# Pacing of the first half's layer-0 row scatter on the GpSimd DMA queue

A Trainium2 kernel in raw Bass, reviewed for correctness before it was run.

## The reference

~~~python
import numpy as np
import jax
import jax.numpy as jnp
def _softmax(x, axis=-1):
    return jax.nn.softmax(x, axis=axis)
def _gelu(x):
    return jax.nn.gelu(x, approximate=True)
def _silu(x):
    return jax.nn.silu(x)
def _sigmoid(x):
    return jax.nn.sigmoid(x)
def _layernorm(x, axis=-1, eps=1e-05):
    m = jnp.mean(x, axis=axis, keepdims=True)
    v = jnp.var(x, axis=axis, keepdims=True)
    return (x - m) / jnp.sqrt(v + eps)
def _scatter_add(tgt, idx, src, axis=0):
    return tgt.at[idx].add(src)
def _segment_sum(src, seg, n):
    return jax.ops.segment_sum(src, seg, n)
kernel_name = 'mk_adj_ffn_d2_adj_r2_99be3e'
def setup_inputs(seed: int=0):
    np.random.seed(seed)
    _w = jnp.asarray
    def _rec_inputs():
        import jax
        import jax.numpy as jnp
        _gk = jax.random.key(seed)
        x = -0.0003929 + 0.9999 * jax.random.normal(jax.random.fold_in(_gk, 1), (32, 256, 128), jnp.float32)
        _a = jax.random.bernoulli(jax.random.fold_in(_gk, 2), 0.0078125, (256, 256))
        _af = _a.astype(jnp.float32)
        _af = _af / jnp.maximum(_af.sum(-1, keepdims=True), 1.0)
        adj = _af
        return (x, adj)
    x, adj = _rec_inputs()
    def _L0_gnn_setup():
        import jax, jax.numpy as jnp
        import numpy as np
        B, N, D = (128, 256, 128)
        def _make_adj(k):
            a = jax.random.uniform(k, (N, N), dtype=jnp.float32)
            mask = (jax.random.uniform(jax.random.fold_in(k, 1), (N, N)) < 4.0 / N).astype(jnp.float32)
            a = a * mask
            return a / (a.sum(axis=1, keepdims=True) + 1e-08)
        key = jax.random.key(seed)
        ks = jax.random.split(key, 8)
        x = jax.random.normal(ks[0], (B, N, D), dtype=jnp.float32)
        adj_in = _make_adj(ks[1])
        adj_out = _make_adj(ks[2])
        bias_in = jax.random.normal(ks[3], (N, D), dtype=jnp.float32) * 0.02
        bias_out = jax.random.normal(ks[4], (N, D), dtype=jnp.float32) * 0.02
        gate_w_in = jax.random.normal(ks[5], (D, 1), dtype=jnp.float32) * 0.02
        gate_b_in = jnp.zeros((N, 1), dtype=jnp.float32)
        gate_w_out = jax.random.normal(ks[6], (D, 1), dtype=jnp.float32) * 0.02
        gate_b_out = jnp.zeros((N, 1), dtype=jnp.float32)
        loop_gate = jax.random.normal(ks[7], (D, 1), dtype=jnp.float32) * 0.02
        return {'x': x, 'adj_in': adj_in, 'adj_out': adj_out, 'bias_in': bias_in, 'bias_out': bias_out, 'gate_w_in': gate_w_in, 'gate_b_in': gate_b_in, 'gate_w_out': gate_w_out, 'gate_b_out': gate_b_out, 'loop_gate': loop_gate}
    _L0_gnn_all = _L0_gnn_setup()
    _L0_gnn_in = {k: v for k, v in _L0_gnn_all.items() if k in ('bias_in', 'bias_out', 'gate_w_in', 'gate_b_in', 'gate_w_out', 'gate_b_out', 'loop_gate')}
    del _L0_gnn_all
    def _L0_ffn_setup():
        import jax, jax.numpy as jnp
        import numpy as np
        C = 128
        HID = 512
        E = 8
        TEMP = 1.0
        key = jax.random.key(seed)
        ks = jax.random.split(key, 7)
        x = jax.random.normal(ks[0], (8, 8192, C), dtype=jnp.float32)
        W1 = jax.random.normal(ks[1], (C, HID), dtype=jnp.float32) * 0.02
        b1 = jnp.zeros((HID,), dtype=jnp.float32)
        Wg = jax.random.normal(ks[2], (HID, E), dtype=jnp.float32) * 0.02
        bg = jnp.zeros((E,), dtype=jnp.float32)
        Wd = jax.random.normal(ks[3], (E, HID, C), dtype=jnp.float32) * 0.02
        bd = jnp.zeros((E, C), dtype=jnp.float32)
        return {'x': x, 'W1': W1, 'b1': b1, 'Wg': Wg, 'bg': bg, 'Wd': Wd, 'bd': bd}
    _L0_ffn_all = _L0_ffn_setup()
    _L0_ffn_in = {k: v for k, v in _L0_ffn_all.items() if k in ('W1', 'b1', 'Wg', 'bg', 'Wd', 'bd')}
    del _L0_ffn_all
    def _L1_gnn_setup():
        import jax, jax.numpy as jnp
        import numpy as np
        B, T, D, H = (64, 1024, 128, 128)
        MAX_SKIP = 4
        def _lstm_last(Wih, Whh, bih, bhh, xs):
            N, _, Hd = xs.shape
            bias = bih + bhh
            def step(carry, x_t):
                h, c = carry
                g = x_t @ Wih.T + h @ Whh.T + bias
                i, f, gg, o = jnp.split(g, 4, axis=-1)
                c = jax.nn.sigmoid(f) * c + jax.nn.sigmoid(i) * jnp.tanh(gg)
                h = jax.nn.sigmoid(o) * jnp.tanh(c)
                return ((h, c), None)
            init = (jnp.zeros((N, Hd), xs.dtype), jnp.zeros((N, Hd), xs.dtype))
            (h_last, _), _ = jax.lax.scan(step, init, jnp.swapaxes(xs, 0, 1))
            return h_last
        key = jax.random.key(seed)
        ks = jax.random.split(key, 8)
        s = 0.05
        x = jax.random.normal(ks[0], (B, T, D), jnp.float32)
        adj = jax.random.uniform(ks[1], (T, T), jnp.float32) / T
        Wg0 = jax.random.normal(ks[2], (D, H), jnp.float32) * s
        bg0 = jnp.zeros((H,), jnp.float32)
        Wg1 = jax.random.normal(ks[3], (H, H), jnp.float32) * s
        bg1 = jnp.zeros((H,), jnp.float32)
        Wih = jax.random.normal(ks[4], (MAX_SKIP, 4 * H, H), jnp.float32) * s
        Whh = jax.random.normal(ks[5], (MAX_SKIP, 4 * H, H), jnp.float32) * s
        bih = jax.random.normal(ks[6], (MAX_SKIP, 4 * H), jnp.float32) * s
        bhh = jax.random.normal(ks[7], (MAX_SKIP, 4 * H), jnp.float32) * s
        return dict(x=x, adj=adj, Wg0=Wg0, bg0=bg0, Wg1=Wg1, bg1=bg1, Wih=Wih, Whh=Whh, bih=bih, bhh=bhh)
    _L1_gnn_all = _L1_gnn_setup()
    _L1_gnn_in = {k: v for k, v in _L1_gnn_all.items() if k in ('Wg0', 'bg0', 'Wg1', 'bg1', 'Wih', 'Whh', 'bih', 'bhh')}
    del _L1_gnn_all
    def _L1_ffn_setup():
        import jax, jax.numpy as jnp
        import numpy as np
        N_EXPERTS = 8
        TOP_K = 2
        key = jax.random.key(seed)
        ks = jax.random.split(key, 5)
        B, T, C, E, H = (8, 1024, 128, 8, 341)
        scale = 1.0 / np.sqrt(C)
        return {'x': jax.random.normal(ks[0], (B, T, C), dtype=jnp.float32), 'router_w': jax.random.normal(ks[1], (E, C), dtype=jnp.float32) * scale, 'w1': jax.random.normal(ks[2], (E, H, C), dtype=jnp.float32) * scale, 'w2': jax.random.normal(ks[3], (E, C, H), dtype=jnp.float32) * (1.0 / np.sqrt(H)), 'w3': jax.random.normal(ks[4], (E, H, C), dtype=jnp.float32) * scale}
    _L1_ffn_all = _L1_ffn_setup()
    _L1_ffn_in = {k: v for k, v in _L1_ffn_all.items() if k in ('router_w', 'w1', 'w2', 'w3')}
    del _L1_ffn_all
    return {'x': x, 'adj': adj, 'L0_gnn_bias_in': _L0_gnn_in['bias_in'], 'L0_gnn_bias_out': _L0_gnn_in['bias_out'], 'L0_gnn_gate_w_in': _L0_gnn_in['gate_w_in'], 'L0_gnn_gate_b_in': _L0_gnn_in['gate_b_in'], 'L0_gnn_gate_w_out': _L0_gnn_in['gate_w_out'], 'L0_gnn_gate_b_out': _L0_gnn_in['gate_b_out'], 'L0_gnn_loop_gate': _L0_gnn_in['loop_gate'], 'L0_ffn_W1': _L0_ffn_in['W1'], 'L0_ffn_b1': _L0_ffn_in['b1'], 'L0_ffn_Wg': _L0_ffn_in['Wg'], 'L0_ffn_bg': _L0_ffn_in['bg'], 'L0_ffn_Wd': _L0_ffn_in['Wd'], 'L0_ffn_bd': _L0_ffn_in['bd'], 'L1_gnn_Wg0': _L1_gnn_in['Wg0'], 'L1_gnn_bg0': _L1_gnn_in['bg0'], 'L1_gnn_Wg1': _L1_gnn_in['Wg1'], 'L1_gnn_bg1': _L1_gnn_in['bg1'], 'L1_gnn_Wih': _L1_gnn_in['Wih'], 'L1_gnn_Whh': _L1_gnn_in['Whh'], 'L1_gnn_bih': _L1_gnn_in['bih'], 'L1_gnn_bhh': _L1_gnn_in['bhh'], 'L1_ffn_router_w': _L1_ffn_in['router_w'], 'L1_ffn_w1': _L1_ffn_in['w1'], 'L1_ffn_w2': _L1_ffn_in['w2'], 'L1_ffn_w3': _L1_ffn_in['w3']}
def reference(x, adj, L0_gnn_bias_in, L0_gnn_bias_out, L0_gnn_gate_w_in, L0_gnn_gate_b_in, L0_gnn_gate_w_out, L0_gnn_gate_b_out, L0_gnn_loop_gate, L0_ffn_W1, L0_ffn_b1, L0_ffn_Wg, L0_ffn_bg, L0_ffn_Wd, L0_ffn_bd, L1_gnn_Wg0, L1_gnn_bg0, L1_gnn_Wg1, L1_gnn_bg1, L1_gnn_Wih, L1_gnn_Whh, L1_gnn_bih, L1_gnn_bhh, L1_ffn_router_w, L1_ffn_w1, L1_ffn_w2, L1_ffn_w3):
    import jax
    import jax.numpy as jnp
    def _L0_gnn_ref(x, adj_in, adj_out, bias_in, bias_out, gate_w_in, gate_b_in, gate_w_out, gate_b_out, loop_gate):
        import jax, jax.numpy as jnp
        import numpy as np
        B, N, D = (128, 256, 128)
        def _make_adj(k):
            a = jax.random.uniform(k, (N, N), dtype=jnp.float32)
            mask = (jax.random.uniform(jax.random.fold_in(k, 1), (N, N)) < 4.0 / N).astype(jnp.float32)
            a = a * mask
            return a / (a.sum(axis=1, keepdims=True) + 1e-08)
        msg_in = (jnp.einsum('nm,bmd->bnd', adj_in, x) + bias_in) * jax.nn.sigmoid(x @ gate_w_in + gate_b_in)
        msg_out = (jnp.einsum('nm,bmd->bnd', adj_out, x) + bias_out) * jax.nn.sigmoid(x @ gate_w_out + gate_b_out)
        msg_loop = x * jax.nn.sigmoid(x @ loop_gate)
        return jax.nn.relu(msg_in + msg_out + msg_loop)
    def _L0_ffn_ref(x, W1, b1, Wg, bg, Wd, bd):
        import jax, jax.numpy as jnp
        import numpy as np
        C = 128
        HID = 512
        E = 8
        TEMP = 1.0
        orig_shape = x.shape
        xf = x.reshape(-1, orig_shape[-1])
        H = jax.nn.gelu(xf @ W1 + b1, approximate=False)
        probs = jax.nn.softmax((H @ Wg + bg) / TEMP, axis=-1)
        assign = jnp.argmax(probs, axis=-1)
        out = jnp.zeros_like(xf)
        for e in range(Wd.shape[0]):
            y = H @ Wd[e] + bd[e]
            sel = (assign == e)[:, None]
            out = out + jnp.where(sel, probs[:, e:e + 1] * y, 0.0)
        return out.reshape(orig_shape)
    def _L1_gnn_ref(x, adj, Wg0, bg0, Wg1, bg1, Wih, Whh, bih, bhh):
        import jax, jax.numpy as jnp
        import numpy as np
        B, T, D, H = (64, 1024, 128, 128)
        MAX_SKIP = 4
        def _lstm_last(Wih, Whh, bih, bhh, xs):
            N, _, Hd = xs.shape
            bias = bih + bhh
            def step(carry, x_t):
                h, c = carry
                g = x_t @ Wih.T + h @ Whh.T + bias
                i, f, gg, o = jnp.split(g, 4, axis=-1)
                c = jax.nn.sigmoid(f) * c + jax.nn.sigmoid(i) * jnp.tanh(gg)
                h = jax.nn.sigmoid(o) * jnp.tanh(c)
                return ((h, c), None)
            init = (jnp.zeros((N, Hd), xs.dtype), jnp.zeros((N, Hd), xs.dtype))
            (h_last, _), _ = jax.lax.scan(step, init, jnp.swapaxes(xs, 0, 1))
            return h_last
        h = jax.nn.relu(jnp.einsum('ts,bsh->bth', adj, x @ Wg0 + bg0))
        h = jax.nn.relu(jnp.einsum('ts,bsh->bth', adj, h @ Wg1 + bg1))
        Bv, Tv, Hd = h.shape
        for p in range(1, MAX_SKIP + 1):
            nw = Tv // p
            wins = h[:, :nw * p, :].reshape(Bv * nw, p, Hd)
            last = _lstm_last(Wih[p - 1], Whh[p - 1], bih[p - 1], bhh[p - 1], wins)
            idx = jnp.arange(nw) * p + (p - 1)
            h = h.at[:, idx, :].set(last.reshape(Bv, nw, Hd))
        return h
    def _L1_ffn_ref(x, router_w, w1, w2, w3):
        import jax, jax.numpy as jnp
        import numpy as np
        N_EXPERTS = 8
        TOP_K = 2
        B, T, C = x.shape
        flat = x.reshape(-1, C)
        logits = flat @ router_w.T
        probs = jax.nn.softmax(logits, axis=-1)
        topk_probs, topk_idx = jax.lax.top_k(probs, TOP_K)
        topk_probs = topk_probs / (jnp.sum(topk_probs, axis=-1, keepdims=True) + 1e-09)
        onehot = jax.nn.one_hot(topk_idx, N_EXPERTS, dtype=flat.dtype)
        gates = jnp.einsum('nk,nke->ne', topk_probs, onehot)
        h1 = jnp.einsum('nc,ehc->neh', flat, w1)
        h3 = jnp.einsum('nc,ehc->neh', flat, w3)
        h = jax.nn.silu(h1) * h3
        y = jnp.einsum('neh,ech->nec', h, w2)
        out = jnp.einsum('ne,nec->nc', gates, y)
        return out.reshape(B, T, C)
    x = x + _L0_gnn_ref(_layernorm(x, axis=-1), adj, adj, L0_gnn_bias_in, L0_gnn_bias_out, L0_gnn_gate_w_in, L0_gnn_gate_b_in, L0_gnn_gate_w_out, L0_gnn_gate_b_out, L0_gnn_loop_gate)
    x = x + _L0_ffn_ref(_layernorm(x, axis=-1), L0_ffn_W1, L0_ffn_b1, L0_ffn_Wg, L0_ffn_bg, L0_ffn_Wd, L0_ffn_bd)
    x = x + _L1_gnn_ref(_layernorm(x, axis=-1), adj, L1_gnn_Wg0, L1_gnn_bg0, L1_gnn_Wg1, L1_gnn_bg1, L1_gnn_Wih, L1_gnn_Whh, L1_gnn_bih, L1_gnn_bhh)
    x = x + _L1_ffn_ref(_layernorm(x, axis=-1), L1_ffn_router_w, L1_ffn_w1, L1_ffn_w2, L1_ffn_w3)
    return x
_drawn_inputs = setup_inputs
def setup_inputs(seed=0):
    import zlib
    import numpy as np
    out = dict(_drawn_inputs(seed))
    spreads = {'L0_gnn_gate_b_in': (0.0, 0.422),
     'L0_gnn_gate_b_out': (0.0, 0.38),
     'L0_ffn_b1': (0.0, 0.44),
     'L0_ffn_bg': (0.0, 0.1),
     'L0_ffn_bd': (0.0, 0.298),
     'L1_gnn_bg0': (0.0, 0.8),
     'L1_gnn_bg1': (0.0, 0.694)}
    factors = {'L0_gnn_bias_in': 3.59,
     'L0_gnn_bias_out': 3.659,
     'L0_ffn_W1': 2.837,
     'L0_ffn_Wg': 2.819,
     'L0_ffn_Wd': 3.15,
     'L1_gnn_Wg0': 5.395,
     'L1_gnn_Wg1': 4.782,
     'L1_gnn_Wih': 3.279,
     'L1_gnn_Whh': 7.125}
    for name, (base, spread) in spreads.items():
        noise = np.random.default_rng([zlib.crc32(name.encode()), seed]).standard_normal(out[name].shape)
        drawn = base * np.exp(spread * noise) if base else spread * noise
        out[name] = jnp.asarray(drawn.astype(out[name].dtype))
    for name, factor in factors.items():
        out[name] = (out[name] * factor).astype(out[name].dtype)
    return out
~~~

## The kernel before

This version passed the check below.

Parts that the change does not touch are left out, as marked.

~~~python
from contextlib import ExitStack, contextmanager
import concourse.bass as bass
from concourse import mybir
P = 128
F32 = mybir.dt.float32
I32 = mybir.dt.int32
U32 = mybir.dt.uint32
ALU = mybir.AluOpType
ACT = mybir.ActivationFunctionType
AX_X = mybir.AxisListType.X
PE_ENGINE = mybir.EngineType.PE
DVE_ENGINE = mybir.EngineType.DVE
SP_ENGINE = mybir.EngineType.SP
LN_EPS = 1e-5
RSQRT_MAGIC = 0x5F3759DF
TOPK_EPS = 1e-9
BANK = 512
QUAD = 32
def bcast(ap, axis, n):
    v = ap.unsqueeze(axis)
    shape = list(v.shape)
    shape[axis] = n
# ... lines 23 to 35 left out
def build(nc, x, adj_t, bias_io, gate_w, gate_b, w1, b1, wg, bg, wd, bd, g0_w, g0_b, g1_w, g1_b, wih_t, whh_t, bih, bhh,
          router_t, up_t, down_t, out):
    TOK, D = x.shape
    NTILE = TOK // P
    N = adj_t.shape[0]
    MC = N // P
    E = router_t.shape[1]
    HID = w1.shape[1]
    KH = HID // P
    UP = up_t.shape[2] // 2
    KU = -(-UP // P)
    HC = UP // KU
    MAX_SKIP = wih_t.shape[0]
    GATES = 4
    assert D == P and E == 8 and MC == 2 and MAX_SKIP == 4 and HC * KU == UP
    HALVES = 2
    NH = NTILE // HALVES
    NSLOT0 = -(-(NH + E - 1) // 4) * 4
    NSLOT1 = -(-(2 * NH + E - 1) // 8) * 8
    with ExitStack() as ctx:
        def sb(name, shape, dt=F32):
            return ctx.enter_context(nc.sbuf_tensor("sb_" + name, shape, dt))
        def sem(name):
            return ctx.enter_context(nc.semaphore(name))
        DR = D + 4
        sorted_in = [nc.dram_tensor(f"sorted_in{h}", [NSLOT0 * P, D], F32, kind="Internal").ap() for h in range(HALVES)]
        sorted_out = [nc.dram_tensor(f"sorted_out{h}", [NSLOT0 * P, D], F32, kind="Internal").ap() for h in range(HALVES)]
        expert_in = [nc.dram_tensor(f"expert_in{h}", [NSLOT1 * P, DR], F32, kind="Internal").ap() for h in range(HALVES)]
        PADS = HALVES * NSLOT1 * P
        expert_out = nc.dram_tensor("expert_out", [PADS + 2 * TOK, D], F32, kind="Internal").ap()
        X = sb("X", [P, NTILE, D])
# ... lines 67 to 69 left out
        XN = R1[:, :].rearrange("p (t d) -> p t d", d=D)
        XR = R1[:, 0:NH * DR].rearrange("p (t d) -> p t d", d=DR)
        xn = [sb(f"xn{u}", [P, 8, D]) for u in range(2)]
        XS = sb("XS", [P, 2 * 8 * DR])
# ... lines 74 to 92 left out
        BIG = sb("BIG", [P, 4 * 2 * UP + E * KU * D])
# ... lines 94 to 107 left out
        ST = sb("ST", [P, NTILE, 6])
        MEAN = sb("MEAN", [P, NTILE])
        RSTD = sb("RSTD", [P, NTILE])
# ... lines 111 to 114 left out
        LG = sb("LG", [P, NTILE, E])
        NMR = sb("NMR", [P, NTILE])
        GT = sb("GT", [P, NTILE])
# ... lines 118 to 122 left out
        bank = [ctx.enter_context(nc.psum_tensor(f"bank{i}", [P, BANK], F32)) for i in range(8)]
# ... lines 124 to 133 left out
        NX = 8
# ... lines 135 to 158 left out
        WA_ALL, WB_ALL, W_ALL = 16 * len(loads_a), 16 * len(loads_b), 16 * len(loads_w)
        NA = NTILE // 8
# ... lines 161 to 165 left out
        LN_BATCHES = ((0, 1), (1, 4), (4, 8))
        GATE_BATCHES = ((0, 1), (1, 4), (4, 6), (6, 8))
# ... lines 168 to 176 left out
        ZW = 8 * D
# ... lines 178 to 193 left out
        NG = NTILE // 4
        Ht = [view(R2, u * KH * BANK, KH, BANK) for u in range(2)]
        EH = E * NH
# ... lines 197 to 211 left out
        def flat(v):
            return v.rearrange("p e t -> p (e t)")
        s_scat = {l: [sem(f"{'bd'[l]}_scattered{h}") for h in range(HALVES)] for l in range(2)}
        s_gath = [sem(f"b_gathered{i}") for i in range(NX)]
        b2_in = [sem("b2_in0"), sem("b2_in1")]
# ... lines 217 to 226 left out
        F = R2
        WK = NH * P
# ... lines 229 to 245 left out
        RING = 8
# ... lines 247 to 254 left out
        NF = NH // 8
# ... lines 256 to 259 left out
        GH = NH // MC
# ... lines 261 to 270 left out
        NL = len(lstm_steps)
        assert all(cw * GH <= BANK for p, t, s, w0, cw in lstm_steps)
        SCATTER_STEP = 8
# ... lines 274 to 296 left out
                        body(2 * h + (mid + j), h + (mid + j) // 2, (mid + j) % 2, False, False)
            for g in range(mid + 2 * n, end):
                body(g, g // 2, g % 2, False, g == end - 1 and not more)
        def run_pairs(eng, first, end, body):
            at = first
            if at % 2:
                body(at, at // 2, 1)
                at += 1
            n = (end - at) // 2
            with eng.Fori(0, n) as h:
                for j in range(2):
                    body(2 * h + (at + j), h + at // 2, j)
            if (end - at) % 2:
                body(end - 1, (end - 1) // 2, 0)
        def wait_from(eng, semaphore, value):
            if not (isinstance(value, int) and value == 0):
                eng.wait_ge(semaphore, value)
        def turns(eng, half, body):
            straight = 1 if half == 0 else 0
            if straight:
                body(0, 0)
            with eng.Fori(0, NGH // 2 - straight) as h:
                h0 = h + straight
                body(2 * h + (2 * straight + half * NGH), h0)
        def known_below(g, n):
            return isinstance(g, int) and g < n
        NGH = NG // HALVES
        NXH = NX // HALVES
        B2H = NB2 // HALVES
        D2H = ND2 // HALVES
        ZEROS0, ZEROS = 16 * HALVES * (NSLOT0 * D // ZW), 16 * HALVES * (NSLOT0 * D // ZW + -(-NSLOT1 * DR // ZW))
        @block.sync
        def _(sp):
            for g in range(NX):
                sp.dma_start(X[:, 8 * g:8 * g + 8, :],
                             x.rearrange("(t p) d -> p t d", p=P)[:, 8 * g:8 * g + 8, :]).then_inc(x_in[g], 16)
                if g == 0:
                    for dst, src in loads_a:
                        sp.dma_start(dst, src).then_inc(wa_in, 16)
            for dst, src in loads_b:
                sp.dma_start(dst, src).then_inc(wb_in, 16)
            for dst, src in loads_w:
                sp.dma_start(dst, src).then_inc(w_in, 16)
            sp.wait_ge(zero_ready, 1)
            sp.wait_ge(w_in, W_ALL)
            for rows in sorted_in + expert_in:
                zv = rows.rearrange("(p n) d -> p (n d)", p=P)
                n = zv.shape[1]
                for i in range(0, n, ZW):
                    sp.dma_start(zv[:, i:min(i + ZW, n)], zero[:, 0:min(ZW, n - i)]).then_inc(zeroed, 16)
            def rows_of(rows, g, n):
                return rows[bass.ds(g * (n * P), n * P), :].rearrange("(t p) d -> p t d", p=P)
            def b2_store(g, k, u):
                half = b2_half[1]
                sp.wait_ge(b2_yo, g + 1)
                sp.dma_start(rows_of(sorted_out[half], g - half * B2H, 4), yb[u]).then_inc(b2_out[u], 16)
            def b2_load(g, u):
                half = b2_half[0]
                if not known_below(g, 2):
                    sp.wait_ge(b2_tr, g - 1)
                sp.dma_start(xs[u][:, 0:4, :], rows_of(sorted_in[half], g - half * B2H, 4)).then_inc(b2_in[u], 16)
            b2_half = [0, 0]
            def b2_both(g, k, u):
                b2_load(g, u)
                b2_store(g - 2, k - 1, u)
            sp.wait_ge(s_scat[0][0], 16 * NH)
            sp.wait_ge(a_t1, NA)
            b2_load(0, 0)
            b2_load(1, 1)
            for half in range(HALVES):
                first = half * B2H
                if half > 0:
                    sp.wait_ge(s_scat[0][half], 16 * NH)
                    b2_half[0] = half
                    for g in range(first, first + 2):
                        b2_both(g, g // 2, g % 2)
                b2_half[1] = half
                run_pairs(sp, first + 2, first + B2H, b2_both)
            for g in range(NB2 - 2, NB2):
                b2_store(g, g // 2, g % 2)
            sp.wait_ge(b2_y, NB2)
            sp.wait_ge(b2_yo, NB2)
            dv = down_sb.rearrange("p (e k d) -> p e k d", k=KU, d=D)
            for k in range(KU):
                sp.dma_start(dv[0:HC, :, k, :],
                             down_t[:, k * HC:(k + 1) * HC, :].rearrange("e p d -> p e d")).then_inc(up_in, 16)
            def d2_load(g):
                half, u = g // D2H, g % 2
                if g >= 2:
                    sp.wait_ge(d2_tr, g - 1)
                    sp.wait_ge(d2_meta, g - 1)
                sp.dma_start(xe[u], rows_of(expert_in[half], g - half * D2H, 8)).then_inc(d2_in[u], 16)
            def d2_weights(g):
                tile_list = tile_e[:, :, :].rearrange("a h s -> a (h s)")
                _, er = nc.values_load_multi_w_load_instructions(
                    tile_list[0:1, 8 * g:8 * g + 8], engines=[SP_ENGINE], min_val=0, max_val=E - 1,
                    skip_runtime_bounds_check_because="clamped to the last expert where it is computed")
                for j in range(8):
                    if g > 0:
                        sp.wait_ge(d2_h, 8 * g - 7 + j)
                    elif j == 4:
                        sp.wait_ge(l_g, HALVES * gates_before[NL])
                    sp.dma_start(wst[j], up_t[bass.ds(er[j], 1), :, :].rearrange("a p n -> p (a n)")).then_inc(d2_up_in[j], 16)
            def d3_load(half):
                sp.wait_ge(s_scat[1][HALVES - 1], 32 * NH)
                for i in range(RING):
                    sp.wait_ge(d2_out[i], 128 * len(range(i, (half + 1) * D2H, RING)))
                if half > 0:
                    sp.wait_ge(d3_x, 2 * NF)
                for i in range(NF):
                    t0 = half * NH + 8 * i
                    sp.dma_start(both[i], expert_out[PADS + 2 * P * t0:PADS + 2 * P * (t0 + 8), :].rearrange(
                        "(t p k) d -> p t k d", p=P, k=2)).then_inc(y_in[half * NF + i], 16)
            def d3_store(half):
                for i in range(NF):
                    g = half * NF + i
                    sp.wait_ge(d3_x, 2 * g + 2)
                    sp.dma_start(out.rearrange("(t p) d -> p t d", p=P)[:, 8 * g:8 * g + 8, :],
                                 X[:, 8 * g:8 * g + 8, :]).then_inc(out_sem, 16)
            sp.wait_ge(rd.tiles, 1)
            d2_weights(0)
            sp.wait_ge(s_scat[1][0], 32 * NH)
            d2_load(0)
            d2_load(1)
            for g in range(1, ND2):
                if g + 1 < ND2:
                    if g + 1 == D2H:
                        sp.wait_ge(s_scat[1][1], 32 * NH)
                    d2_load(g + 1)
                d2_weights(g)
                if g == D3_LOAD:
                    d3_load(0)
                if g == ND2 - 1:
                    d3_store(0)
            d3_load(1)
            d3_store(1)
            sp.wait_ge(out_sem, 16 * NX)
        @block.gpsimd
        def _(pool):
            def step(ins):
                ins.then_inc(pool_step, 1)
                n_pool[0] += 1
                pool.wait_ge(pool_step, n_pool[0])
            pool.memset(zero, 0.0).then_inc(zero_ready, 1)
            step(pool.memset(ident[:, :], 0.0))
            step(pool.affine_select(out=ident[:, :], in_=ident[:, :], compare_op=ALU.not_equal, fill=1.0, base=0,
                                    pattern=[[-1, P]], channel_multiplier=1))
            pool.memset(wg_sb[:, :, E:QUAD], 0.0)
            step(pool.memset(pick[:, :], 0.0))
            for q in range(P // QUAD):
                step(pool.affine_select(out=pick[:, :], in_=pick[:, :], compare_op=ALU.not_equal, fill=1.0, base=-q * QUAD,
                                        pattern=[[-1, E]], channel_multiplier=1))
            pool.memset(ones_row[:, :], 1.0)
            step(pool.memset(ones[:, :], 1.0))
            step(pool.affine_select(out=before[:, :], in_=ones[:, :], compare_op=ALU.is_gt, fill=0.0, base=0,
                                    pattern=[[1, P]], channel_multiplier=-1))
            pool.iota(rank_e[:, :], [[-1, E]], base=E, channel_multiplier=0, allow_small_or_imprecise_dtypes=True)
            pool.iota(iota_t[:, :], [[P, NH]], base=0, channel_multiplier=0, allow_small_or_imprecise_dtypes=True)
            pool.iota(pair_row[:, :], [[2 * P, NTILE]], base=PADS, channel_multiplier=2, allow_small_or_imprecise_dtypes=True)
            pool.iota(pad_row[:, :], [[P, HALVES * NSLOT1]], base=0, channel_multiplier=1, allow_small_or_imprecise_dtypes=True)
            pool.iota(iota_s[:, :], [[1, NSLOT1]], base=0, channel_multiplier=0,
                      allow_small_or_imprecise_dtypes=True).then_inc(const_ready, 1)
            def ln_finish(lo, hi, negated, done):
                me, ve, mo, vo = (ST[:, lo:hi, i] for i in (1, 2, 4, 5))
                s, d, v, t = (ln_p[:, i, 0:hi - lo] for i in range(4))
                guess = ln_pi[:, 0:hi - lo]
                pool.tensor_tensor(s, me, mo, ALU.add)
                pool.tensor_tensor(d, me, mo, ALU.subtract)
                step(pool.tensor_tensor(v, ve, vo, ALU.add))
                pool.tensor_scalar(MEAN[:, lo:hi], s, 0.5, None, ALU.mult)
                pool.tensor_scalar(v, v, 1.0 / D, LN_EPS, ALU.mult, ALU.add)
                step(pool.tensor_scalar(d, d, 0.5, None, ALU.mult))
                step(pool.tensor_tensor(d, d, d, ALU.mult))
                step(pool.tensor_tensor(v, v, d, ALU.add))
                step(pool.tensor_scalar(guess, v.bitcast(I32), -0.5, float(RSQRT_MAGIC), ALU.mult, ALU.add))
                y = guess.bitcast(F32)
                for i in range(3):
                    step(pool.tensor_tensor(t, y, y, ALU.mult))
                    step(pool.tensor_tensor(t, t, v, ALU.mult))
                    step(pool.tensor_scalar(t, t, -0.5, 1.5, ALU.mult, ALU.add))
                    ins = pool.tensor_tensor(RSTD[:, lo:hi], y, t, ALU.mult)
                    if i < 2 or negated:
                        step(ins)
                    y = RSTD[:, lo:hi]
                if negated:
                    step(pool.tensor_tensor(t, MEAN[:, lo:hi], RSTD[:, lo:hi], ALU.mult))
                    ins = pool.tensor_scalar(NMR[:, lo:hi], t, -1.0, None, ALU.mult)
                ins.then_inc(done, 1)
            for first, end in LN_BATCHES:
                pool.wait_ge(a_st, end)
                ln_finish(8 * first, 8 * end, True, a_ln)
            for g in range(1, NA - 1):
                pool.wait_ge(a_st2, g + 1)
                ln_finish(8 * g, 8 * g + 8, False, a_rstd)
            def scatter(layer, half, r, K):
                pool.wait_ge(r.tiles, half + 1)
                if half == 0:
                    pool.wait_ge(zeroed, ZEROS)
                rows, src = (sorted_in, XN[:, half * NH:(half + 1) * NH, :]) if layer == 0 else (expert_in, XR)
                for t in range(half * NH, (half + 1) * NH):
                    if (layer, half) == (0, 1):
                        pool.wait_ge(b2_h, KH * 2 + 7 * (t - NH) // 8)
                    elif (layer, half) == (1, 0):
                        pool.wait_ge(l_h, NL + SCATTER_STEP + (NL - 1 - SCATTER_STEP) * t // NH)
                    for k in range(K):
                        pool.indirect_dma_start(
                            out=rows[half], out_offset=bass.IndirectOffsetOnAxis(ap=dest_i[:, k, t:t + 1], axis=0),
                            in_=src[:, t - half * NH, :], in_offset=None).then_inc(s_scat[layer][half], 16)
            def gather(half):
                done = (half + 1) * B2H
                pool.wait_ge(b2_out[0], 16 * (done - done // 2))
                pool.wait_ge(b2_out[1], 16 * (done // 2))
                pool.wait_ge(s_scat[0][half], 16 * NH)
                for t in range(half * NH, (half + 1) * NH):
                    i = t - half * NH
                    if half == 0:
                        pool.wait_ge(b2_h, KH * (B2H + 1) + 7 * i // 8)
                    elif i < 3 * NGH:
                        pool.wait_ge(c1_h, i // 3 + 1)
                    else:
                        pool.wait_ge(l_h, i - 3 * NGH + 1)
                    pool.indirect_dma_start(
                        out=XN[:, t, :], out_offset=None, in_=sorted_out[half],
                        in_offset=bass.IndirectOffsetOnAxis(ap=dest_i[:, 0, t:t + 1], axis=0)).then_inc(s_gath[t // 8], 16)
            def rows_home(i):
                pool.wait_ge(d2_yo, i + 1)
                pool.indirect_dma_start(
                    out=expert_out, out_offset=bass.IndirectOffsetOnAxis(ap=slot_row[:, i:i + 1], axis=0),
                    in_=yd[i // 8 % RING][:, i % 8, :], in_offset=None).then_inc(d2_out[i // 8 % RING], 16)
            for half in range(HALVES):
                scatter(0, half, rb, 1)
            for half in range(HALVES):
                gather(half)
            scatter(1, 0, rd, 2)
            def rows_in(i):
                t, k = NH + i // 2, i % 2
                pool.indirect_dma_start(
                    out=expert_in[1], out_offset=bass.IndirectOffsetOnAxis(ap=dest_i[:, k, t:t + 1], axis=0),
                    in_=XR[:, t - NH, :], in_offset=None).then_inc(s_scat[1][1], 16)
            pool.wait_ge(rd.tiles, HALVES)
            n_in = n_home = 0
            for slot in range(2 * NH + 8 * ND2):
                pool.wait_ge(d2_h, min(8 + 2 * slot // 3, 8 * ND2))
                if slot % 4 < 3 and n_in < 2 * NH:
                    rows_in(n_in)
                    n_in += 1
                else:
                    rows_home(n_home)
                    n_home += 1
        @block.scalar
        def _(act):
            def copy_xt(r, g, u):
                act.wait_ge(r.tr, g + 1)
                act.activation(xt[u][:, 0:BANK], bank[u][:, :], ACT.Copy).then_inc(r.xt, 1)
            act.wait_ge(wa_in, WA_ALL)
            def z_norm(g):
                act.wait_ge(a_ln, batch_of(g, LN_BATCHES) + 1)
                for t in range(8 * g + 4, 8 * g + 8):
                    ins = act.activation(XN[:, t, :], X[:, t, :], ACT.Identity, scale=RSTD[:, t:t + 1], bias=NMR[:, t:t + 1])
                ins.then_inc(z_xn2, 1)
            def z_copy(g):
                if g >= 2:
                    act.wait_ge(z_z, g - 1)
                for h in range(2):
                    act.wait_ge(z_tr, 2 * g + h + 1)
                    act.activation(zt[g % 2][:, h * BANK:(h + 1) * BANK], bank[h][:, :], ACT.Copy).then_inc(z_xt, 1)
            def z_tanh(i):
                first, end = GATE_BATCHES[i]
                act.wait_ge(z_zb, i + 1)
                act.activation(th[:, 8 * first:8 * end, :], zb[:, 8 * first:8 * end, :], ACT.Tanh, scale=0.5).then_inc(z_th, 1)
            def a_gated(g, first, end):
                if first == 0:
                    act.wait_ge(z_s, batch_of(g, GATE_BATCHES) + 1)
                    if g > 0:
                        act.wait_ge(a_t1, g)
                for j in range(first, end):
                    t = 8 * g + j % 8
                    if j < 8:
                        ins = act.activation(q2[:, j, :], bias_sb[:, j % MC, 1, :], ACT.Copy, scale=sg[:, t, 1:2])
                    else:
                        ins = act.activation(q3[:, j - 8, :], XN[:, t, :], ACT.Copy, scale=sg[:, t, 2:3])
                    if j == 7:
                        ins.then_inc(a_c2, 1)
                    elif j == 15:
                        ins.then_inc(a_c3, 1)
            act.wait_ge(const_ready, 1)
            act.activation(GT[:, 0:1], ones[:, 0:1], ACT.Gelu)
            z_norm(0)
            z_copy(0)
            z_tanh(0)
            a_gated(0, 0, 16)
            for g in range(1, 4):
                z_norm(g)
            for g in range(1, 4):
                z_copy(g)
            z_tanh(1)
            a_gated(1, 0, 16)
            act.wait_ge(wb_in, WB_ALL)
            def b1_copy(b):
                act.wait_ge(rb.tr, b + 1)
                act.activation(xt[b // 2 % 2][:, b % 2 * BANK:(b % 2 + 1) * BANK], bank[b % 2][:, :], ACT.Copy).then_inc(rb.xt, 1)
            def b1_gelu(b, c):
                act.wait_ge(rb.h, KH * b + c + 1)
                if c == 0 and b >= 2:
                    act.wait_ge(b1_part, b - 1)
                act.activation(Ht[b % 2][:, c, :], bank[2 + c % 2][:, :], ACT.Gelu, bias=b1_sb[:, c:c + 1]).then_inc(rb.act, 1)
            def b1_part_copy(b):
                act.wait_ge(b1_part, b + 1)
                if b >= 2:
                    act.wait_ge(rb.lg, b - 1)
                act.activation(part_sb[b % 2], bank[6][:, :], ACT.Copy).then_inc(b1_part_sb, 1)
            def route_copies(layer, r, half):
                w = space[layer, half]
                act.wait_ge(r.ranks, half + 1)
                act.activation(flat(w.rank), bank[1][:, 0:EH], ACT.Copy)
                act.activation(flat(w.tot), bank[1][:, EH:2 * EH], ACT.Copy).then_inc(r.ranks_sb, 1)
            def route_exp(layer, r, half):
                w = space[layer, half]
                act.wait_ge(r.flat, 2 * half + 1)
                act.activation(w.w1, w.w2, ACT.Exp).then_inc(r.flat, 1)
            b1_copy(0)
            b1_copy(1)
            z_norm(4)
            z_norm(5)
            for p in range(NA):
                g = p + 2
                for c in range(KH):
                    b1_gelu(2 * p, c)
                    if p < 2 and c == 1:
                        z_copy(4 + 2 * p)
                    if g < NA:
                        a_gated(g, *((0, 4), (4, 8), (8, 11), (11, 14))[c])
                    if c == (0 if p == NA // HALVES else 2) and p > 0:
                        b1_part_copy(2 * p - 1)
                for c in range(KH):
                    b1_gelu(2 * p + 1, c)
                    if c == 0 and g < NA:
                        a_gated(g, 14, 16)
                    if p < 2 and c == 0:
                        z_copy(5 + 2 * p)
                    if c == 1:
                        b1_part_copy(2 * p)
                        if p < 2:
                            z_tanh(2 + p)
                        if p == 0:
                            z_norm(6)
                            z_norm(7)
                    if c == 2 and p == NA // HALVES:
                        route_copies(0, rb, 0)
                    if c >= 2 and p + 1 < NA:
                        b1_copy(2 * p + c)
                if p == NA // HALVES:
                    route_exp(0, rb, 0)
            b1_part_copy(NG - 1)
            copy_xt(r2, 0, 0)
            def hidden_body(r, routed):
                def body(g, k, u, first, last):
                    for c in range(KH):
                        act.wait_ge(r.h, KH * g + c + 1)
                        if c == 0 and not known_below(g, 2):
                            act.wait_ge(r.lg, g - 1)
                        act.activation(Ht[u][:, c, :], bank[2 + c][:, :], ACT.Gelu, bias=b1_sb[:, c:c + 1]).then_inc(r.act, 1)
                    if first:
                        route_copies(0, rb, routed)
                        route_exp(0, rb, routed)
                    if not last:
                        copy_xt(r, g + 1, 1 - u)
                return body
            sweep(act, 0, NB2, hidden_body(r2, HALVES - 1))
            for half in range(HALVES):
                act.wait_ge(b3_x, (half + 1) * NH)
                def g_act(g0, h0):
                    for u in range(2):
                        act.wait_ge(c1_ax, g0 + u + 1)
                        act.activation(axt[u], bank[4 * u][:, :], ACT.Copy).then_inc(c1_axc, 1)
                    for u in range(2):
                        act.wait_ge(c1_hb, g0 + u + 1)
                        act.activation(h1[u], hb[u], ACT.Relu).then_inc(c1_hr, 1)
                    for u in range(2):
                        act.wait_ge(c1_g, g0 + u + 1)
                        act.activation(Fb[:, bass.ds((2 * h0 + u) * 2, 2), :],
                                       bank[4 * u + 3][:, :].rearrange("p (b n) -> p b n", n=N), ACT.Relu).then_inc(c1_f, 1)
                turns(act, half, g_act)
                funcs = (ACT.Sigmoid, ACT.Sigmoid, ACT.Tanh, ACT.Sigmoid)
                for n, (p, t, s, w0, cw) in enumerate(lstm_steps):
                    c = cw * GH
                    steps0, gates0 = half * NL, half * gates_before[NL]
                    if n >= 2:
                        act.wait_ge(l_h, steps0 + n - 1)
                    for i, k in enumerate(gates_of(t)):
                        act.wait_ge(l_g, gates0 + gates_before[n] + i + 1)
                        act.activation(gb[s][k][:, 0:c], bank[4 * s + k][:, 0:c], funcs[k],
                                       bias=lb_sb[:, (p - 1) * GATES + k:(p - 1) * GATES + k + 1]).then_inc(l_act, 1)
                    act.wait_ge(l_c, steps0 + n + 1)
                    act.activation(tcs[s][:, 0:c], cst[s][:, 0:c], ACT.Tanh).then_inc(l_tc, 1)
                act.wait_ge(l_h, (half + 1) * NL)
                def turn(g0, h0):
                    for u in range(2):
                        wait_from(act, t_tr, g0)
                        act.activation(xt[u][:, 0:BANK].rearrange("p (b n) -> p b n", n=N),
                                       Fb[:, bass.ds((2 * h0 + u) * 2, 2), :], ACT.Copy).then_inc(t_st, 1)
# ... lines 698 to 727 left out
        def _(pe):
# ... lines 729 to 785 left out
            def hidden(r, g, u):
                pe.wait_ge(r.xt, g + 1)
                for c in range(KH):
                    if not known_below(g, 1):
                        pe.wait_ge(r.act, KH * (g - 1) + c + 1)
                    pe.matmul(bank[2 + c][:, :], w1_sb[:, c * P:(c + 1) * P], xt[u][:, 0:BANK],
                              start=True, stop=True).then_inc(r.h, 1)
            def rank(layer, r, half):
                m = flat(space[layer, half].mask)
                pe.wait_ge(r.mask, half + 1)
                pe.matmul(bank[1][:, 0:EH], before[:, :], m, start=True, stop=True)
# ... lines 797 to 1028 left out
        def _(dve):
# ... lines 1030 to 1159 left out
            class Places:
                def __init__(self, layer, half, r, K, nslot):
                    self.w, self.half, self.r, self.K, self.nslot = space[layer, half], half, r, K, nslot
                    self.lo, self.hi = half * NH, (half + 1) * NH
                def begin(self):
# ... lines 1165 to 1314 left out
            for half in range(HALVES):
# ... lines 1316 to 1375 left out
                half_now[0] = half
                dve.wait_ge(s_scat[1][0] if half > 0 else s_gath[NX - 1], 32 * NH if half > 0 else 16 * 8)
                route(rd, half, nsd)
                in_d[half].begin()
# ... lines 1380 to 1428 left out
def layouts(i):
    import numpy as np
    c = np.ascontiguousarray
    N = i["adj"].shape[0]
    E, H, C = i["L1_ffn_w1"].shape
# ... lines 1434 to 1453 left out
def kernel(**inputs):
# ... lines 1455 to 1460 left out
    aps = [nc.dram_tensor(name, a.shape, mybir.dt.from_np(a.dtype), kind="ExternalInput").ap()
           for name, a in arrays.items()]
    out = nc.dram_tensor("out", arrays["x"].shape, F32, kind="ExternalOutput").ap()
# ... lines 1464 to 1467 left out
~~~

## The change

The layer-0 scatter of the first half issues 32 indirect DMAs from GpSimd, one per 128-token tile, into `sorted_in[0]`. The change bounds how many of them are in flight. From the third tile on, GpSimd waits until the scatter's own completion semaphore shows all but the latest DMA done, so that at most two are outstanding. The other three scatters keep their existing pacing by compute progress.

~~~diff
--- before.py
+++ after.py
@@ -493,8 +493,10 @@
                 if half == 0:
                     pool.wait_ge(zeroed, ZEROS)
                 rows, src = (sorted_in, XN[:, half * NH:(half + 1) * NH, :]) if layer == 0 else (expert_in, XR)
                 for t in range(half * NH, (half + 1) * NH):
+                    if (layer, half) == (0, 0) and t >= 2:
+                        pool.wait_ge(s_scat[0][0], 16 * (t - 1))
                     if (layer, half) == (0, 1):
                         pool.wait_ge(b2_h, KH * 2 + 7 * (t - NH) // 8)
                     elif (layer, half) == (1, 0):
                         pool.wait_ge(l_h, NL + SCATTER_STEP + (NL - 1 - SCATTER_STEP) * t // NH)
~~~

## The check

The check is the build for the chip, then a run in the instruction-level simulator with its race detector on. The run must end, and the outputs must be finite and agree with the reference within bounds. The ways it can end:

A. it passes
B. a data race: two accesses to the same memory (SBUF, PSUM or DRAM) that nothing orders, a PSUM bank conflict among them
C. a semaphore race: a wait that different increments can meet, or an increment or clear that is not ordered with a wait and can change what the wait sees
D. deadlock or hang: instructions wait on each other for ever, whether the build finds the cycle, the simulator stops, or the run times out
E. NaN or inf turns up in an output or on the way
F. wrong values: finite, but they differ from the reference by more than the check allows
G. a read of memory that was never written or still holds another tile's data, or an access out of bounds
H. the build refuses the kernel: no space, an operand or instruction that the hardware rules do not allow, or a check of the builder such as low-precision accumulation
I. the chip stops the program with an error

## The review, before the run

Sizes: TOK = 32·256 = 8192, so NTILE = 64, NH = 32, NSLOT0 = 40 and NSLOT1 = 72. The new branch runs for `(layer, half) == (0, 0)`, t = 2..31, giving 30 waits of values 16, 32, ..., 480 on `s_scat[0][0]`.

**Counts.** Each DMA ends in `.then_inc(s_scat[layer][half], 16)`. With K = 1 the half's total is 16·32 = 512. Before DMA t, t DMAs have been issued, worth 16·t, and the wait asks for 16·(t-1). It is always reachable, and at most two DMAs are outstanding afterwards if completions come in order. `s_scat[0][0]` has no other incrementer in the code shown.

**Deadlock.** GpSimd waits only on DMAs it has already issued, whose inputs were gated earlier by `pool.wait_ge(r.tiles, half + 1)` and `pool.wait_ge(zeroed, ZEROS)` (480). Nothing those DMAs need comes from later GpSimd work. SP's `sp.wait_ge(s_scat[0][0], 16 * NH)` still sees 512. The scatter is only slower.

**Data.** Sources, destinations and offsets are untouched. The rows of `dest_i` are distinct slots, as before. Readers of `sorted_in[0]` still wait for the full 512. No buffer, PSUM bank, shape or numeric path changes, so wrong values, NaN and stale reads have no new source.

**What a new wait means (least trust).** Take t = 2. DMAs 0 and 1 are both issued, with no wait between them, and both add to `s_scat[0][0]`. The wait is for 16. DMA 0 finishing meets it, but so does DMA 1 finishing first, or a mix such as 9 engine increments from DMA 0 and 7 from DMA 1.

At t = 3 the value 32 should mean DMAs 0 and 1. DMA 2 is in flight too, and because the t = 2 wait proved nothing about DMA 0, it may stand in for either. The same holds for all 30 waits: the last issued DMA is always unordered with the wait and counts on the same semaphore.

The Trainium skill's page "DMA: Bandwidth & Descriptors" says DMAs on one queue are not ordered in completion. It also says two in-flight DMAs sharing a semaphore can fill each other's count, and it asks for one semaphore per in-flight slot.

The rest of the kernel avoids this pattern:
- Loads use a semaphore per slot: `x_in[g]`, `b2_in[u]`, `d2_in[u]`, `d2_up_in[j]`, `y_in[...]`.
- Gathers use `s_gath[t // 8]`, one per group of eight.
- `d2_out[i // 8 % RING]` is one per ring slot and is waited on in whole groups of 128.
- Waits on many-DMA semaphores take the full total: `16 * NH`, `32 * NH`, `ZEROS`, `W_ALL`. The layer-0 scatter even waits for `ZEROS`, although the smaller `ZEROS0` = 160 would cover `sorted_in` alone.

The new line is the only wait in the shown code for a partial count of a semaphore with another of its DMAs still in flight. No data depends on it, since the consumers wait for 512, so it should not show as a data race or a wrong number. A detector that checks which increments can satisfy a wait has a direct reason to object, first at t = 2.

It would pass if the detector treats one GpSimd queue as completing in order, or judges only memory accesses. Two alternating semaphores would have given the same depth unambiguously, provided that the full-count consumers were changed to match.

Chances: A 17%, B 3%, C 76%, D 2%, E 0%, F 1%, G 0%, H 1%, I 0%.

Forecast: C

## The result

The version failed with a semaphore race.

~~~text
SemaphoreRace: Pool (I-1893) waits for semaphore $165 b_scattered0 >= 16, which can be met by Pool (I-1887) (incremented it to 16) and also by Pool (I-1890) (incremented it to 32): on hardware the wait may pass after either.
~~~

## The repair

A later version passed the same check. Against the failing version:

~~~diff
--- before.py
+++ after.py
@@ -206,18 +206,19 @@
         small = sb("small", [P, 6, E])
         wts = sb("wts", [P, 4, NH])
         dest_f = sb("dest_f", [P, 2, NH])
         te = sb("te", [P, HALVES, NSLOT1])
         def by_token(v):
             return v.rearrange("p e t -> p (e t)").rearrange("p (t e) -> p t e", e=E)
         def flat(v):
             return v.rearrange("p e t -> p (e t)")
         s_scat = {l: [sem(f"{'bd'[l]}_scattered{h}") for h in range(HALVES)] for l in range(2)}
+        first_in = [sem(f"b_first_scattered{i}") for i in range(2)]
         s_gath = [sem(f"b_gathered{i}") for i in range(NX)]
         b2_in = [sem("b2_in0"), sem("b2_in1")]
         b2_tr, b2_xt, b2_h, b2_act, b2_y, b2_yo = (sem("b2_" + n) for n in "tr xt h act y yo".split())
         r2 = HiddenSems(b2_tr, b2_xt, b2_h, b2_act, b2_y)
         nsd, nsg = sem("d1_norm_step"), sem("g_norm_step")
         b2_out = [sem("b2_out0"), sem("b2_out1")]
         NB2 = HALVES * NSLOT0 // 4
         xs = [view(XS, u * 8 * D, 8, D) for u in range(2)]
         yb = [view(R3, u * BANK, 4, D) for u in range(2)]
@@ -353,19 +354,20 @@
             def b2_load(g, u):
                 half = b2_half[0]
                 if not known_below(g, 2):
                     sp.wait_ge(b2_tr, g - 1)
                 sp.dma_start(xs[u][:, 0:4, :], rows_of(sorted_in[half], g - half * B2H, 4)).then_inc(b2_in[u], 16)
             b2_half = [0, 0]
             def b2_both(g, k, u):
                 b2_load(g, u)
                 b2_store(g - 2, k - 1, u)
-            sp.wait_ge(s_scat[0][0], 16 * NH)
+            for i in range(2):
+                sp.wait_ge(first_in[i], 8 * NH)
             sp.wait_ge(a_t1, NA)
             b2_load(0, 0)
             b2_load(1, 1)
             for half in range(HALVES):
                 first = half * B2H
                 if half > 0:
                     sp.wait_ge(s_scat[0][half], 16 * NH)
                     b2_half[0] = half
                     for g in range(first, first + 2):
@@ -489,32 +491,37 @@
                 pool.wait_ge(a_st2, g + 1)
                 ln_finish(8 * g, 8 * g + 8, False, a_rstd)
             def scatter(layer, half, r, K):
                 pool.wait_ge(r.tiles, half + 1)
                 if half == 0:
                     pool.wait_ge(zeroed, ZEROS)
                 rows, src = (sorted_in, XN[:, half * NH:(half + 1) * NH, :]) if layer == 0 else (expert_in, XR)
                 for t in range(half * NH, (half + 1) * NH):
                     if (layer, half) == (0, 0) and t >= 2:
-                        pool.wait_ge(s_scat[0][0], 16 * (t - 1))
+                        pool.wait_ge(first_in[t % 2], 16 * (t // 2))
                     if (layer, half) == (0, 1):
                         pool.wait_ge(b2_h, KH * 2 + 7 * (t - NH) // 8)
                     elif (layer, half) == (1, 0):
                         pool.wait_ge(l_h, NL + SCATTER_STEP + (NL - 1 - SCATTER_STEP) * t // NH)
                     for k in range(K):
                         pool.indirect_dma_start(
                             out=rows[half], out_offset=bass.IndirectOffsetOnAxis(ap=dest_i[:, k, t:t + 1], axis=0),
-                            in_=src[:, t - half * NH, :], in_offset=None).then_inc(s_scat[layer][half], 16)
+                            in_=src[:, t - half * NH, :], in_offset=None).then_inc(
+                                first_in[t % 2] if (layer, half) == (0, 0) else s_scat[layer][half], 16)
             def gather(half):
                 done = (half + 1) * B2H
                 pool.wait_ge(b2_out[0], 16 * (done - done // 2))
                 pool.wait_ge(b2_out[1], 16 * (done // 2))
-                pool.wait_ge(s_scat[0][half], 16 * NH)
+                if half == 0:
+                    for i in range(2):
+                        pool.wait_ge(first_in[i], 8 * NH)
+                else:
+                    pool.wait_ge(s_scat[0][half], 16 * NH)
                 for t in range(half * NH, (half + 1) * NH):
                     i = t - half * NH
                     if half == 0:
                         pool.wait_ge(b2_h, KH * (B2H + 1) + 7 * i // 8)
                     elif i < 3 * NGH:
                         pool.wait_ge(c1_h, i // 3 + 1)
                     else:
                         pool.wait_ge(l_h, i - 3 * NGH + 1)
                     pool.indirect_dma_start(
~~~

## Which parts matter

Each of these was run through the same check:

- only the part of the repair at lines 215 to 215 (from `s_gath = [sem(f"b_gathered{i}") for i in range(NX)]`) of the failing version: failed with a semaphore race, as before
- the repair without its part at lines 362 to 362 (from `sp.wait_ge(s_scat[0][0], 16 * NH)`) of the failing version: deadlocked ("DeadlockException: Deadlock detected! / simulate(): machine quiescent with 52 timeline(s) still parked — deadlock: /   core 0 I-112: parked on SemWait { wait: SyncWait { sync_type: semaphore, id: 165, ant_name: Some("b_scattered0"), wait_mode: sem_ge_imm, wait_value: Some(512), wait_reg: None }, receive_overhead_ns: 0 }")
- the repair without its part at lines 498 to 498 (from `pool.wait_ge(s_scat[0][0], 16 * (t - 1))`) of the failing version: deadlocked ("DeadlockException: Deadlock detected! / simulate(): machine quiescent with 52 timeline(s) still parked — deadlock: /   core 0 I-113: parked on SemWait { wait: SyncWait { sync_type: semaphore, id: 169, ant_name: Some("b_first_scattered0"), wait_mode: sem_ge_imm, wait_value: Some(256), wait_reg: None }, receive_overhead_ns: 0 }")
- the repair without its part at lines 506 to 506 (from `in_=src[:, t - half * NH, :], in_offset=None).then_inc(s_scat[layer][h`) of the failing version: deadlocked ("DeadlockException: Deadlock detected! / simulate(): machine quiescent with 52 timeline(s) still parked — deadlock: /   core 0 I-113: parked on SemWait { wait: SyncWait { sync_type: semaphore, id: 169, ant_name: Some("b_first_scattered0"), wait_mode: sem_ge_imm, wait_value: Some(256), wait_reg: None }, receive_overhead_ns: 0 }")
- the repair without its part at lines 511 to 511 (from `pool.wait_ge(s_scat[0][half], 16 * NH)`) of the failing version: deadlocked ("DeadlockException: Deadlock detected! / simulate(): machine quiescent with 17 timeline(s) still parked — deadlock: /   core 0 I-14450: parked on SemWait { wait: SyncWait { sync_type: semaphore, id: 171, ant_name: Some("b_gathered0"), wait_mode: sem_ge_imm, wait_value: Some(128), wait_reg: None }, receive_overhead_ns: 7 }")

## Why

The fault is the added pair of lines in `scatter`: `if (layer, half) == (0, 0) and t >= 2:` and `pool.wait_ge(s_scat[0][0], 16 * (t - 1))`. Every DMA of this half still ends in `.then_inc(s_scat[layer][half], 16)`, so all 32 count on one semaphore. The wait always asks for one DMA less than has been issued.

The message can be placed in the loop. The new waits ask for 16, 32, ..., 480, and only t = 2 asks for 16. The other Pool wait shown on this semaphore, in `gather`, asks for 512. So I-1893 is the wait at t = 2. By then the DMAs of t = 0 and t = 1 have been issued with no completion wait between them. They are I-1887 and I-1890, which in this run took the semaphore to 16 and 32.

The author's meaning is "DMA 0 is done". Nothing orders the two completions, so DMA 1 finishing first also gives 16. The later waits have the same shape, but the printed message names only the first.

The repair alternates two semaphores. `first_in[t % 2]` takes the increment, and `pool.wait_ge(first_in[t % 2], 16 * (t // 2))` is the wait. Before trip t, exactly t // 2 DMAs of that parity have been issued, so the wait asks for all of them. At t = 2 only DMA 0 can give 16, and at t = 3 only DMA 1. The DMA of trip t - 1 may still be in flight, on the other semaphore, so at most two are outstanding, as the change meant. This cures the ambiguity rather than hiding it, because no increment in flight on a semaphore lies beyond the value waited for.

The other two changed waits do not remove the race. They follow the increments to their new place, where each parity totals 16 · 16 = 256 = `8 * NH`. The runs of parts show that the four parts besides the declaration are each needed:

- The declaration of `first_in` alone leaves the same race.
- Without the change at line 362, `sp.wait_ge(s_scat[0][0], 16 * NH)` asks for 512. Nothing increments `b_scattered0` any more, and that is the wait printed.
- Without line 498, Pool's first new wait, at t = 2, reads `b_scattered0`, which stays at 0. Only the DMAs of t = 0 and t = 1 have been issued, so the later wait on SP for `b_first_scattered0` >= 256 can get only 16. The printed line is SP's. Pool's park is deduced.
- Without line 506, the increments stay on `b_scattered0`. Pool's wait at t = 2 on `first_in[0]` sees 0, and SP parks on the same printed wait.
- Without line 511, Pool reaches `gather(0)` after both layer-0 scatters and waits there for 512 on a semaphore that no longer moves. The gathers below that wait are never issued. The printed waiter on `b_gathered0` >= 128 needs eight of them. Its line is not shown.

No part of the repair is idle, since the other four all name the declared `first_in`. Returning to the unpaced version also passes, as the earlier check shows. A wait for `16 * t` on the single semaphore would be unambiguous with one DMA in flight (not run).

The evidence does not settle whether the pacing gains any time, or whether any other depth would pass.

## On a chip

The Trainium skill, page "DMA: Bandwidth & Descriptors", says that two in-flight DMAs sharing a semaphore can fill each other's count, so on a chip the wait can pass before the DMA it means has landed. By the code shown no data depends on that wait, since SP and `gather` wait for all 512; the expected harm is only a looser bound on DMAs in flight, not wrong values.

## The review in hindsight

The forecast was right. The deciding step was working out t = 2: "The wait is for 16. DMA 0 finishing meets it, but so does DMA 1 finishing first". That is the tool's message almost term for term. Separating this from a data race, because "the consumers wait for 512", settled the choice between B and C. The review also described the later repair, two alternating semaphores with the full-count consumers changed to match.

One claim went further than its check: "The new line is the only wait in the shown code for a partial count of a semaphore with another of its DMAs still in flight." In `gather(0)`, `pool.wait_ge(b2_out[0], 16 * (done - done // 2))` asks for 80 of an eventual 160, while SP may go on issuing stores on the same semaphore. The review's list leaves it out. The version before passed with that wait, so the check found nothing ambiguous there; probably the reuse of `yb` orders those stores, but that code is not shown. The forecast did not depend on it.

## What to carry to other kernels

When a throttle is added to a stream of DMAs, count how many have been issued on the semaphore at each wait. If the wait asks for less than the issued total and nothing orders the completions, different DMAs can meet it. Give each in-flight slot its own semaphore, so that each wait asks for everything issued on it. Then move every other waiter of the old semaphore as well: in the runs above, each waiter or incrementer left behind turned the race into a deadlock.
